# A change to a kernel

A Trainium2 kernel in raw Bass. Each change is traced through the code before it is run; then its result is given, and at the end why.

## The inputs

From the reference program:

~~~python
kernel_name = 'mk_adj_preln_d1_adj_256_38f256'
_drawn_inputs = setup_inputs
def setup_inputs(seed: int = 0):
    np.random.seed(seed)
    _w = jnp.asarray
    def _rec_inputs():
        import jax
        import jax.numpy as jnp
        _gk = jax.random.key(seed)
        x = -0.0005207 + 1.001 * jax.random.normal(jax.random.fold_in(_gk, 1), (8192, 256), jnp.float32)
        _w = (1.0 + jnp.arange(8192, dtype=jnp.float32)) ** -0.5
        _w = _w / _w.mean()
        _pij = jnp.clip(0.000488281 * _w[:, None] * _w[None, :], 0.0, 1.0)
        _a = jax.random.uniform(jax.random.fold_in(_gk, 2), (8192, 8192)) < _pij
        _a = jnp.logical_or(_a, jnp.eye(8192, dtype=bool))
        _af = _a.astype(jnp.float32)
        adj = _af
        return x, adj
    x, adj = _rec_inputs()
    def _L0_gnn_setup():
        import jax, jax.numpy as jnp
        import numpy as np
        N = 8192
        F = 256
        NEG_INF = -9000000000000000.0
        ALPHA = 0.2
        THRESH = 1e-06
        key = jax.random.key(seed)
        k1, k2, k3, k4 = jax.random.split(key, 4)
        x = jax.random.normal(k1, (N, F), jnp.float32)
        h0 = jax.random.normal(k2, (N, F), jnp.float32)
        limit = float(np.sqrt(6.0 / (2 * F + 1)) * 1.414)
        a = jax.random.uniform(k3, (2 * F, 1), jnp.float32, -limit, limit)
        temp = jnp.zeros((5,), jnp.float32)
        adj = jax.random.bernoulli(k4, 0.005, (N, N)).astype(jnp.float32)
        adj = jnp.maximum(adj, jnp.eye(N, dtype=jnp.float32))
        return {'x': x, 'h0': h0, 'a': a, 'temp': temp, 'adj': adj, 'l': 1}
    _L0_gnn_all = _L0_gnn_setup()
    _L0_gnn_in = {k: v for k, v in _L0_gnn_all.items() if k in ('h0', 'a', 'temp', )}
    del _L0_gnn_all
    return {
        "x": x,
        "adj": adj,
        "L0_gnn_h0": _L0_gnn_in["h0"],
        "L0_gnn_a": _L0_gnn_in["a"],
        "L0_gnn_temp": _L0_gnn_in["temp"],
    }
def setup_inputs(seed=0):
    import zlib
    import numpy as np
    out = dict(_drawn_inputs(seed))
    spreads = {'L0_gnn_temp': (0.0, 0.8)}
    factors = {}
    for name, (base, spread) in spreads.items():
        noise = np.random.default_rng([zlib.crc32(name.encode()), seed]).standard_normal(out[name].shape)
        drawn = base * np.exp(spread * noise) if base else spread * noise
        out[name] = jnp.asarray(drawn.astype(out[name].dtype))
    for name, factor in factors.items():
        out[name] = (out[name] * factor).astype(out[name].dtype)
    return out
~~~

## The kernel

This version passes the check below. Parts that the changes do not touch are left out, as marked.

~~~python
import concourse.bass as bass
from concourse import mybir
from contextlib import ExitStack
fp32 = mybir.dt.float32
i32 = mybir.dt.int32
bf16 = mybir.dt.bfloat16
ALU = mybir.AluOpType
ACT = mybir.ActivationFunctionType
AX = mybir.AxisListType
def adj_preln_kernel(nc, x, adj, h0, a, temp, out):
    N, F = x.shape
    P = 128
    NT = N // P
# ... lines 14 to 28 left out
    RING = 4
# ... lines 30 to 35 left out
    FW = 512
# ... lines 37 to 47 left out
    with ctx:
# ... lines 49 to 96 left out
        R = sb("R", [P, 6 * CW + 2 * CB * AUG + AUG])
# ... lines 98 to 114 left out
        KF = KS1 * F
        W2F = W2[:].rearrange("p u n -> p (u n)")
        RINGS = [(R[:, 0:KF] if v == 0 else W2F[:, (v - 1) * KF:v * KF]).rearrange("p (k f) -> p k f", k=KS1) for v in range(RING)]
        XR, H0R, FR, OR = (R[:, KF + i * RING * F:KF + (i + 1) * RING * F].rearrange("p (v f) -> p v f", v=RING) for i in range(4))
        RWR = R[:, KF + 4 * RING * F:KF + 4 * RING * F + RING * P].rearrange("p (v e) -> p v e", v=RING)
        TR = R[:, KF + 4 * RING * F + RING * P:KF + 4 * RING * F + RING * P + 2 * F].rearrange("p (u f) -> p u f", u=2)
# ... lines 121 to 168 left out
        IDT = sb("IDT", [P, RING], i32)
        IDR = sb("IDR", [P, RING, KR], i32)
        WSR = sb("WSR", [P, RING, KR])
# ... lines 172 to 212 left out
        TP = [pb(f"TP{u}", [P, CW]) for u in range(2)]
        ACCS = [pb(f"ACC{u}", [P, 2 * F])[:, 0:F] for u in range(2)]
        ACC = ACCS[0]
        MISC = pb("MISC", [P, 4 * P])
# ... lines 217 to 220 left out
        TURN = TP[1][:, FW:FW + P]
# ... lines 222 to 265 left out
        def at_least(eng, s, v):
            if not (isinstance(v, int) and v <= 0):
# ... lines 268 to 358 left out
        def prepare_scalar(act):
# ... lines 360 to 363 left out
            for g in range(NG):
# ... lines 365 to 374 left out
                for c in (2 * g, 2 * g + 1):
# ... lines 376 to 379 left out
                    nc.scalar.copy(HTB[c % 2], BUILD[c % 2]).then_inc(turn_copied, 1)
# ... lines 381 to 412 left out
        def prepare_vector(dve):
# ... lines 414 to 460 left out
            for g in range(NG):
# ... lines 462 to 468 left out
                if g == 2:
                    own = Steps(dve, self_step, 0, 2)
                    dve.wait_ge(diag_loaded, 16)
                    own(nc.vector.tensor_scalar(SELF[:], SELF[:], 0.0, None, ALU.is_gt))
                    own(nc.vector.tensor_scalar(SELF2[:], SELF[:], 2 * NEG, -NEG, ALU.mult, ALU.add))
                    nc.vector.tensor_tensor(DROP[:], DROP[:], SELF[:], ALU.mult).then_inc(tables_set, 1)
                    own.end()
# ... lines 476 to 502 left out
        acc0_ready = sem("acc0_ready")
        row0_made = sem("row0_made")
# ... lines 505 to 537 left out
        LISTED = 20 + 2 * (NT // 8)
        def turns(eng, body, head, stop, last, between=None):
# ... lines 540 to 550 left out
        def blocks_at(t):
            if isinstance(t, int) and t < HEAD:
                return [(2 * (t - 2), t - 2), (2 * (t - 2) + 1, NT - XB + t - 2)] if t >= 2 else []
            return [(t + XB - 2, t - 2)] if not isinstance(t, int) or t <= FIRST else []
# ... lines 555 to 605 left out
        def first_sync(sp):
            prepare_sync(sp)
            def body(t, q, u, live):
                if isinstance(t, int) and t == NS - 1:
                    sp.wait_ge(row0_made, 1)
                    sp.dma_start(feat_d[0:P, :], F0).then_inc(row0_kept, 16)
                if live(2):
                    ts, qs, us = earlier(t, q, u, 2)
                    if isinstance(ts, int) and ts == 1:
                        sp.wait_ge(prod_ready, 3)
                    else:
                        at_least(sp, feat_made, ts - 1)
                    sp.dma_start(HTS[:, us], haug_d[bass.ds(ts * P + P, P), :]).then_inc(own_h_loaded[us], 16)
                def load_block(i, at, w):
                    at_least(sp, turned0, i - 1)
                    sp.dma_start(SCB[:, w], sc_d[:, bass.ds(at, P)]).then_inc(scb_loaded[w], 16)
                if isinstance(t, int) and t <= HEAD:
                    if t < 2:
                        load_block(t, (NT - XB if t else 0) * P, t)
                    elif t < HEAD - 1:
                        for i, j in blocks_at(t + 1):
                            load_block(i, j * P, i % 2)
                    elif t == HEAD - 1:
                        for i in (2 * XB, 2 * XB + 1):
                            load_block(i, (i - XB) * P, i % 2)
                    else:
                        load_block(t + XB, t * P, u)
                else:
                    if not isinstance(t, int) or t < FIRST:
                        load_block(t + XB, t * P, u)
                if isinstance(t, int) and 2 <= t < HEAD:
                    for k in ((0, 1) if t == 2 else (t - 2,) if t > 3 else ()):
                        if t > 3:
                            sp.wait_ge(prod_ready, t - 1)
                        sp.dma_start(HX[:, k % 2], haug_d[(NT - XB + k) * P:(NT - XB + k + 1) * P, 0:F]).then_inc(hx_loaded[k % 2], 16)
                if live(4):
                    ts, qs, us = earlier(t, q, u, 4)
                    sp.wait_ge(feat_made, ts + 1)
                    sp.dma_start(feat_d[bass.ds(ts * P + P, P), :], FTS[:, us]).then_inc(feat_kept[us], 16)
                if live(-4):
                    for h in range(2):
                        sp.wait_ge(sg_ready[u][h], q + 2)
                        sp.dma_start(W2[:, u, half(h)], adj[bass.ds(t * P + 5 * P, P), half(h)]).then_inc(adj_loaded[u][h], 16)
# ... lines 649 to 680 left out
        def first_scalar(act):
            prepare_scalar(act)
            def weights(t, q, u):
# ... lines 684 to 688 left out
                nc.scalar.copy(SW[:, bass.ds(t + 1, 1)], WS[:, u, K:K + 1]).then_inc(sums_ready, 1)
                diagonals(act, t + 1, u, WS[:, u], diag_begun, diag_ready)
                nc.scalar.copy(WGT[:, bass.ds(t + 1, 1)].rearrange("p a k -> p (a k)"), WS[:, u, 0:KR])
                nc.scalar.copy(IDX[:, bass.ds(t + 1, 1)].rearrange("p a k -> p (a k)"), IDS[:, u])
                nc.scalar.copy(JT[:, bass.ds(t + 1, 1)], IDT[:, u:u + 1])
                act.wait_ge(sums_ready, t + 1)
                nc.scalar.copy(ZQ[:, bass.ds(t + 1, 1)].rearrange("p a k -> p (a k)"), msm[:, u, 2:4]).then_inc(lists_kept, 1)
# ... lines 696 to 705 left out
            def keep0(i, w):
                act.wait_ge(turned0, i + 1)
                nc.scalar.copy(PTB[:, w], TURN).then_inc(ptb_ready, 1)
# ... lines 709 to 723 left out
            def body(t, q, u):
                first_half(t, q, u)
                keep0(t + XB - 2, u)
                weights(t - 2, q - 1, u)
                signs(act, t + 2, q + 1, u, 1)
                edge_weights(t, u)
                weigh0(t + XB - 1, t - 1, q + XB // 2 - 1 + u, 1 - u)
# ... lines 731 to 734 left out
            nc.scalar.copy(f2t[:], BUILD[0][0:NT, 0:P]).then_inc(turn_copied, 1)
# ... lines 736 to 758 left out
        def first_gpsimd(pool):
            prepare_gpsimd(pool)
            def body(t, q, u, live):
                pool.wait_ge(ctl_ready, t + 1)
                pool.wait_ge(prod_ready, t + 1)
                gather_slots(pool, t + 1, G[:, u], IDS[:, u], haug_d, AUG, gathered[u], bounds_check=N - 1, oob_is_err=False)
                pool.wait_ge(tail_ready, t + 1)
                pool.sem_inc(tail_begun, 1)
                gather_tail(pool, G[:, u], IDT[:, u:u + 1], haug_d, AUG, gathered[u], bounds_check=N - 1, oob_is_err=False)
# ... lines 768 to 776 left out
            pool.wait_ge(lists_kept, RING)
# ... lines 778 to 788 left out
        def first_tensor(pe):
# ... lines 790 to 804 left out
            def turn0(i, w):
                pe.wait_ge(sq0_made, 2 * i + 2)
                nc.tensor.transpose(TURN, SCB[:, w], ident[:]).then_inc(turned0, 1)
# ... lines 808 to 816 left out
            def body(t, q, u, live, blocks=1):
                tb, qb, ub = earlier(t, q, u, 2)
                if blocks == 2:
                    turn0(2 * t - 4, 0)
                elif blocks:
                    turn0(t + XB - 2, u)
                if live(2):
                    pe.wait_ge(parts_ready, tb + 1)
                    nc.tensor.matmul(MOV[:, 0:K], RT[:, ub], M24[:], start=True, stop=False)
                    nc.tensor.matmul(MOV[:, 0:KR], ident[:], U[:], start=False, stop=True).then_inc(moved, 1)
                if live(-1):
                    fold(pe, t + 1, q + u, 1 - u, NB // 2, NB)
                if blocks == 2:
                    product0(2 * t - 4, 0, t, q, u)
                    turn0(2 * t - 3, 1)
                elif blocks:
                    product0(t + XB - 2, u, t, q, u)
                if live(2):
                    pe.wait_ge(w_made, tb + 1)
                    nc.tensor.matmul(SPW, RE[:, ub], WS[:, ub, 0:K], start=True, stop=True).then_inc(w_spread, 1)
                    slots = slots_of(pe, tb + 1)
                    pe.wait_ge(diag_begun, tb + 1)
                    first_products(pe, slots, ub, G[:, ub])
                if live(0):
                    pe.wait_ge(counts_ready, t + 1)
                    nc.tensor.matmul(SUMS[:, 0:KC], ONESB[:], RC[:], start=True, stop=True)
                    nc.tensor.matmul(SUMS[:, KC:2 * KC], TRI[:], RC[:], start=True, stop=True).then_inc(sums_made, 1)
                    if live(-2):
                        fold(pe, t + 2, q + 1, u, 0, NB // 4)
                    pe.wait_ge(edges_ready, t + 1)
                    nc.tensor.matmul(SPR, RE[:, u], ED[:], start=True, stop=True).then_inc(spread, 1)
                    if live(-2):
                        fold(pe, t + 2, q + 1, u, NB // 4, NB // 2)
                if blocks == 2:
                    extra0(2 * t - 3, q, u)
                if live(2):
                    pe.wait_ge(diag_ready, tb + 1)
                    pe.wait_ge(rw_ready, tb + 1)
                    other_products(pe, slots, ub, G[:, ub], RW[:, ub], prod_ready)
            pe.sem_inc(prod_ready, 2)
# ... lines 857 to 879 left out
        def first_vector(dve):
# ... lines 881 to 884 left out
            keep = Steps(dve, list_step, 0, LISTED)
            def body(t, q, u, live):
                last = t - NS if isinstance(t, int) else -1
                on, on_b, on_c = (live(l) for l in (0, 2, 3))
                tb, qb, ub = earlier(t, q, u, 2)
                tc, qc, uc = earlier(t, q, u, 3)
                kk = K if isinstance(t, int) and t < HEAD else KL
                soon = isinstance(t, int) and t < RING - 1
                per = 29 + 4 * (kk > 16) + soon
                A_ = Steps(dve, s1_step, (t * 33 if kk > 16 else t * 29 + 4 * HEAD) + (min(t, RING - 1) if kk > 16 else RING - 1), per)
# ... lines 895 to 1022 left out
                if on:
# ... lines 1024 to 1048 left out
                    dve.sem_inc(ctl_ready, 1)
# ... lines 1050 to 1072 left out
            def arrivals():
                key = [lkey[:, 1], lkey[:, 0]]
                keep(ts(key[0], CTL[:, :, 0], 16.0, None, ALU.mult))
                for t, k1 in SOON.items():
                    keep.mark(ts(key[1][:, t:t + 1], key[0][:, t:t + 1], 16.0 * (k1 + 1), 0.0, ALU.subtract, ALU.max))
                keep.mark(nc.vector.memset(key[0][:, 0:1], 0.0))
                keep.need()
                for t in SOON:
                    keep.mark(stt(key[0][:, t:t + 1], key[0][:, t:t + 1], 16.0 * (S0 + 1), key[1][:, t:t + 1], ALU.min, ALU.add))
                keep.need()
                for i in range(4):
                    gap = RING << i
                    keep.mark(tt(key[1][:, gap:NT], key[0][:, gap:NT], key[0][:, 0:NT - gap], ALU.add))
                    keep(nc.vector.tensor_copy(key[1][:, 0:gap], key[0][:, 0:gap]))
                    key.reverse()
                nc.vector.tensor_copy(ARR[:], key[0])
                keep(stt(lkey[:, 2], FLG[:], 0.0, ONE_R[:], ALU.is_gt, ALU.mult, accum_out=ksm[:, 3:4]))
                nc.vector.tensor_copy(COUNT[:], ksm[:, 3:4])
                keep(tt(lkey[:, 1], lkey[:, 2], back[:], ALU.mult))
            def dense_tiles(i0, i1):
                for i in range(i0, i1):
                    a_, b_ = 1 - i % 2, i % 2
                    keep(mx(lkey[:, 2, 8 * i:8 * i + 8], lkey[:, a_]))
                    keep(swap(lkey[:, b_], lkey[:, 2, 8 * i:8 * i + 8], lkey[:, a_], 0.0))
                if i1 == NT // 8:
                    keep(ts(lkey[:, 0], lkey[:, 2], -1.0, float(NT), ALU.mult, ALU.add))
                    keep.mark(ts(LIST[:], lkey[:, 0], float(NT - 1), None, ALU.min))
                    keep.end()
# ... lines 1101 to 1191 left out
        def each_dense(eng, body, before=None, after=None):
# ... lines 1193 to 1220 left out
            def body(n):
                d = tile_of(sp, n)
                sp.wait_ge(a_free, n + 1)
                sp.wait_ge(early, 16 * EARLY)
                sp.dma_start(F2B, f2_d.rearrange("t p -> (t p)").rearrange("(one n) -> one n", one=1).broadcast_to([P, N])).then_inc(f2b_loaded, 16)
                for c in range(2 * CP):
                    sp.dma_start(A[:, c * CW:(c + 1) * CW], adj[bass.ds(d * P, P), c * CW:(c + 1) * CW]).then_inc(a_loaded, 16)
                sp.wait_ge(feat_free, n + 1)
                sp.dma_start(HT, haug_d[bass.ds(d * P, P), :]).then_inc(ht_loaded, 16)
                with sp.Fori(0, CP) as c2:
                    for u in range(2):
                        sp.wait_ge(mm_done[u], n * CP + c2 + 1)
                        sp.dma_start(HB[:, u], haug_c[bass.ds(2 * c2 + u, 1)].rearrange("c p b f -> (c p) b f")).then_inc(hb_loaded[u], 16)
            each_dense(sp, body, lambda: meet(sp, 1), lambda: meet(sp, 2))
        def dense_scalar(act):
            def before():
                meet(act, 1)
                act.sem_inc(a_free, 1)
            def body(n):
                d = tile_of(act, n)
                for c2 in range(CP):
                    for u in range(2):
                        act.wait_ge(att_step, 2 * (n * CP + c2) + u + 1)
                        act.wait_ge(a_loaded, 2 * CP * (16 * n + 16))
                        nc.scalar.activation(SGD[:, u], chunk(A, c2, u), ACT.Sign, scale=2.0 ** 100, bias=ABOVE[:]).then_inc(sgn_ready, 1)
                act.wait_ge(max_ready, n + 1)
                def score(c2, u):
                    nc.scalar.activation(SC[:, u], chunk(A, c2, u), ACT.Identity, bias=F1[:, bass.ds(d, 1)]).then_inc(sc_ready, 1)
                def weigh(c2, u):
                    cc = n * CP + c2
                    act.wait_ge(tp_done[u], cc + 1)
                    act.wait_ge(lr_ready, 2 * cc + u + 1)
                    nc.scalar.activation(PC[:, u], SC[:, u], ACT.Exp,
                                         bias=dsm[:, 1:2], accum_out=Zc[:, bass.ds(2 * c2 + u, 1)]).then_inc(pc_ready, 1)
                    act.wait_ge(pc_ready, 2 * cc + u + 1)
                    nc.scalar.activation(SQJ[:, u], PC[:, u], ACT.Square,
                                         accum_out=Qc[:, bass.ds(2 * c2 + u, 1)]).then_inc(sq_done, 1)
                ahead(act, n, score, weigh)
                act.drain().then_inc(a_free, 1)
            each_dense(act, body, before, lambda: meet(act, 2))
        def dense_vector(dve):
            def before():
                meet(dve, 1)
                for u in range(2):
                    dve.sem_inc(att_step, 1)
                    dve.sem_inc(pt_free[u], 1)
                    dve.sem_inc(pt_ready[u], 1)
                dve.sem_inc(acc_free, 1)
                dve.sem_inc(feat_free, 1)
            def body(n):
                d = tile_of(dve, n)
                with dve.Fori(0, CP) as c2:
                    for u in range(2):
                        cc = n * CP + c2
                        dve.wait_ge(f2b_loaded, 16 * n + 16)
                        dve.wait_ge(sgn_ready, 2 * cc + u + 1)
                        nc.vector.scalar_tensor_tensor(chunk(A, c2, u), SGD[:, u], NEG, chunk(F2B, c2, u), ALU.mult, ALU.min).then_inc(att_step, 1)
                        dve.wait_ge(att_step, 2 * cc + u + 3)
                        nc.vector.reduce_max(Mc[:, bass.ds(2 * c2 + u, 1)], chunk(A, c2, u), AX.X)
                step = Steps(dve, d_step, n * 14, 14)
                step(dve.drain())
                step(nc.vector.reduce_max(dsm[:, 10:11], Mc[:], AX.X))
                step(nc.vector.tensor_scalar(dsm[:, 11:12], F1[:, bass.ds(d, 1)], dsm[:, 10:11], None, ALU.add))
                step(nc.vector.scalar_tensor_tensor(dsm[:, 0:1], dsm[:, 11:12], ALPHA, dsm[:, 11:12], ALU.mult, ALU.max))
                nc.vector.tensor_scalar_mul(dsm[:, 1:2], dsm[:, 0:1], -1.0).then_inc(max_ready, 1)
                def leak(c2, u):
                    dve.wait_ge(sc_ready, 2 * (n * CP + c2) + u + 1)
                    nc.vector.scalar_tensor_tensor(SC[:, u], SC[:, u], ALPHA, SC[:, u], ALU.mult, ALU.max).then_inc(lr_ready, 1)
                def turned(c2, u):
                    cc = n * CP + c2
                    dve.wait_ge(pt_free[u], cc + 1)
                    dve.wait_ge(tp_done[u], cc + 2)
                    nc.vector.tensor_copy(PT[:, u], TP[u][:]).then_inc(pt_ready[u], 1)
                ahead(dve, n, leak, turned)
                dve.wait_ge(sq_done, (n + 1) * 2 * CP)
                step(nc.vector.reduce_sum(dsm[:, 2:3], Zc[:], AX.X))
                step(nc.vector.reciprocal(dsm[:, 3:4], dsm[:, 2:3]))
                step(nc.vector.reduce_sum(dsm[:, 4:5], Qc[:], AX.X))
                step(nc.vector.tensor_tensor(dsm[:, 5:6], dsm[:, 4:5], dsm[:, 3:4], ALU.mult))
                step(nc.vector.scalar_tensor_tensor(dsm[:, 6:7], dsm[:, 5:6], 0.5, dsm[:, 3:4], ALU.mult, ALU.mult))
                nc.vector.tensor_copy(INVZ[:, bass.ds(d, 1)], dsm[:, 3:4])
                step(nc.vector.tensor_copy(ROWS[:, bass.ds(d, 1)], dsm[:, 6:7]))
                dve.wait_ge(ht_loaded, 16 * n + 16)
                dve.wait_ge(acc_ready, n + 1)
                last = feat_steps(step, ACC, HT[:, 0:F], dsm[:, 3:4], dsm[:, 6:7], dsm[:, 7:8], T0[:], FT)
                last.then_inc(feat_ready, 1)
                dve.wait_ge(feat_ready, n + 1)
                dve.sem_inc(acc_free, 1)
                step.end()
            each_dense(dve, body, before, lambda: meet(dve, 2))
        def dense_gpsimd(pool):
            def body(n):
                d = tile_of(pool, n)
                with pool.Fori(0, CP) as c2:
                    for u in range(2):
                        cc = n * CP + c2
                        pool.wait_ge(pt_ready[u], cc + 2)
                        pool.dma_start(pt_d[bass.ds(n, 1), :, bass.ds((2 * c2 + u) * CW, CW)].rearrange("n p c -> (n p) c"),
                                       PT[:, u]).then_inc(pt_stored[u], 16)
                        pool.wait_ge(pt_stored[u], cc * 16 + 16)
                        pool.wait_ge(mm_done[u], cc + 2)
                        pool.sem_inc(pt_free[u], 1)
                pool.wait_ge(feat_ready, n + 1)
                pool.dma_start(feat_d[bass.ds(d * P, P), :], FT).then_inc(feat_stored, 16)
                pool.wait_ge(feat_stored, 16 * n + 16)
                pool.sem_inc(feat_free, 1)
            each_dense(pool, body, lambda: meet(pool, 1), lambda: meet(pool, 2))
        def dense_tensor(pe):
            def before():
                meet(pe, 1)
                for u in range(2):
                    pe.sem_inc(mm_done[u], 1)
                    pe.sem_inc(tp_done[u], 1)
            def body(n):
                pe.wait_ge(acc_free, n + 1)
                nc.tensor.matmul(ACC, zeros[:], a_row[:, 0:F], start=True, stop=False)
                def turn(c2, u):
                    cc = n * CP + c2
                    pe.wait_ge(pt_ready[u], cc + 1)
                    pe.wait_ge(pc_ready, 2 * cc + u + 1)
                    for b in range(CB):
                        ins = nc.tensor.transpose(TP[u][:, b * P:(b + 1) * P], PC[:, u, b * P:(b + 1) * P], ident[:])
                    ins.then_inc(tp_done[u], 1)
                def multiply(c2, u):
                    cc = n * CP + c2
                    pe.wait_ge(pt_ready[u], cc + 2)
                    pe.wait_ge(hb_loaded[u], 16 * cc + 16)
                    for b in range(CB):
                        ins = nc.tensor.matmul(ACC, PT[:, u, b * P:(b + 1) * P], HB[:, u, b, 0:F], start=False, stop=False)
                    ins.then_inc(mm_done[u], 1)
                ahead(pe, n, turn, multiply)
                nc.tensor.matmul(ACC, zeros[:], a_row[:, 0:F], start=False, stop=True).then_inc(acc_ready, 1)
            each_dense(pe, body, before, lambda: meet(pe, 2))
        def out_steps(step, acc, xr, fr, h0r, invz, rows, s, t, o, products=None):
            step(nc.vector.scalar_tensor_tensor(s[:, 0:1], rows, coe[:, 1:2], one_c0[:, 0:1], ALU.mult, ALU.add))
            step(nc.vector.tensor_tensor(s[:, 1:2], s[:, 0:1], coe[:, 3:4], ALU.mult))
            step(nc.vector.tensor_tensor(s[:, 1:2], coe[:, 1:2], s[:, 1:2], ALU.subtract))
            step(nc.vector.tensor_tensor(s[:, 1:2], s[:, 1:2], invz, ALU.mult))
            step(nc.vector.scalar_tensor_tensor(t, fr, s[:, 0:1], xr, ALU.mult, ALU.add))
            step(nc.vector.scalar_tensor_tensor(t, h0r, one_c0[:, 1:2], t, ALU.mult, ALU.add))
            if products:
                products[2].wait_ge(products[0], products[1])
            return nc.vector.scalar_tensor_tensor(o, acc, s[:, 1:2], t, ALU.mult, ALU.add)
        SGF = SG[:].rearrange("p u w -> p (u w)").bitcast(fp32)
        PT2 = SGF[:, 0:2 * CW].rearrange("p (u c) -> p u c", u=2)
        FB2 = SGF[:, 2 * CW:2 * CW + 2 * CB * F].rearrange("p (u b f) -> p u b f", u=2, b=CB)
        XD, H0D, FD, OD = (SGF[:, 2 * CW + 2 * CB * F + i * F:2 * CW + 2 * CB * F + (i + 1) * F] for i in range(4))
        ACC2 = OWNB[:, 0:F]
        OWN = KF + 4 * RING * F + RING * P + 2 * F
        PTR = R[:, OWN:OWN + RING * P].rearrange("p (v e) -> p v e", v=RING)
        TD, OD0 = (R[:, OWN + RING * P + i * F:OWN + RING * P + (i + 1) * F] for i in range(2))
        PTT = OD0.rearrange("p (u e) -> p u e", u=2)
        ACC3 = MISC[:, 0:F]
        p2_loaded = [sem(f"p2_loaded{u}") for u in range(2)]
        p2_used = [sem(f"p2_used{u}") for u in range(2)]
        own_loaded = sem("own_loaded")
        weighed2 = sem("weighed2")
        turned2 = sem("turned2")
        kept2 = sem("kept2")
        acc2_ready = sem("acc2_ready")
        acc2_free = sem("acc2_free")
        e_step = sem("e_step")
        out_ready = sem("out_ready")
        out_stored = sem("out_stored")
        own_free = sem("own_free")
        out_placed = sem("out_placed")
        t2_loaded = [sem(f"t2_loaded{v}") for v in range(RING)]
        staged = sem("staged")
        gathered2 = [sem(f"gathered2{v}") for v in range(RING)]
        diag2_begun = sem("diag2_begun")
        diag2_ready = sem("diag2_ready")
        prod2_ready = sem("prod2_ready")
        s4_step = sem("s4_step")
        out_made = sem("out_made")
        out_kept = [sem(f"out_kept{v}") for v in range(RING)]
        S0A, S1A = SELF, SELF2
        def ring_turns(eng, body, rounds, lag):
            for t in range(RING * rounds):
                body(t, 0, t, lambda l: 0 <= t - l < NT)
            with eng.Fori(rounds, NT // RING) as r:
                for v in range(RING):
                    body(RING * r + v, r, v, lambda l: True)
            for t in range(NT, NT + lag):
                body(t, t // RING, t % RING, lambda l: 0 <= t - l < NT)
        def ring_earlier(t, r, v, l):
            return t - l, r - (l + RING - 1 - v) // RING, (v - l) % RING
        def second_sync(sp):
            def body(t, r, v, live):
                if live(0):
                    sp.wait_ge(out_made, t - 3 + RING)
                    sp.dma_start(XR[:, v], x[bass.ds(t * P, P), :]).then_inc(t2_loaded[v], 16)
                    sp.dma_start(H0R[:, v], h0[bass.ds(t * P, P), :]).then_inc(t2_loaded[v], 16)
                    sp.dma_start(FR[:, v], feat_d[bass.ds(t * P, P), :]).then_inc(t2_loaded[v], 16)
# ... lines 1414 to 1419 stand in the diff
                        sp.wait_ge(out_made, ts_ + 1 + RING)
                        sp.dma_start(out[bass.ds(ts_ * P, P), :], OR[:, vs]).then_inc(out_kept[vs], 16)
            def dense(n):
                d = tile_of(sp, n)
                sp.wait_ge(own_free, n + 1)
                sp.dma_start(XD, x[bass.ds(d * P, P), :]).then_inc(own_loaded, 16)
                sp.dma_start(H0D, h0[bass.ds(d * P, P), :]).then_inc(own_loaded, 16)
                sp.dma_start(FD, feat_d[bass.ds(d * P, P), :]).then_inc(own_loaded, 16)
                with sp.Fori(0, CP) as c2:
                    for u in range(2):
                        sp.wait_ge(p2_used[u], n * CP + c2 + 1)
                        sp.dma_start(PT2[:, u], pt_d[bass.ds(n, 1), :, bass.ds((2 * c2 + u) * CW, CW)].rearrange("n p c -> (n p) c")).then_inc(p2_loaded[u], 16)
                        sp.dma_start(FB2[:, u], feat_c[bass.ds(2 * c2 + u, 1)].rearrange("c p b f -> (c p) b f")).then_inc(p2_loaded[u], 16)
                sp.wait_ge(out_ready, n + 1)
                sp.dma_start(dense_d[bass.ds(n * P, P), :], OD).then_inc(out_stored, 16)
                sp.wait_ge(out_stored, 16 * n + 16)
                sp.sem_inc(own_free, 1)
            def place(n):
                d = tile_of(sp, n)
                sp.dma_start(out[bass.ds(d * P, P), :], dense_d[bass.ds(n * P, P), :]).then_inc(out_placed, 16)
                sp.wait_ge(out_placed, 16 * n + 16)
                sp.sem_inc(own_free, 1)
            sp.sem_inc(own_free, 1)
            each_dense(sp, dense)
            sp.wait_ge(prod_ready, NS + 2)
            ring_turns(sp, body, 1, 3)
            sp.wait_ge(row0_made, 2)
            sp.dma_start(out[0:P, :], OD0).then_inc(row0_kept, 16)
            sp.wait_ge(row0_kept, 32)
            for v in range(RING):
# ... lines 1450 to 1463 stand in the diff
                if isinstance(t, int) and t == 0:
                    return
                pool.wait_ge(staged, t + 1)
                if isinstance(t, int):
                    other_gathers(t)
                else:
                    gather_slots(pool, t, RINGS[v], IDR[:, v], feat_d, F, gathered2[v])
                gather_tail(pool, RINGS[v], IDT[:, v:v + 1], feat_d, F, gathered2[v])
            def gather(t, k, arrived):
                pool.indirect_dma_start(out=RINGS[t][:, k], out_offset=None, in_=feat_d,
                                        in_offset=bass.IndirectOffsetOnAxis(ap=IDR[:, t, k:k + 1], axis=0)).then_inc(arrived, 16)
            def other_gathers(t):
                slots = slots_of(pool, t)
                for k in range(S0):
                    with pool.If(slots > k + 1):
                        gather(t, k, gathered2[t])
                for k in range(SOON[t], KR, 2):
                    with pool.If(slots > k + 1):
                        gather(t, k, gathered2[t])
                        gather(t, k + 1, gathered2[t])
            def dense(n):
                pool.wait_ge(staged, RING)
                for t, k1 in SOON.items():
                    for k in range(S0, k1):
                        gather(t, k, early)
                pool.wait_ge(early, 16 * EARLY * n + 32 * EARLY)
            each_dense(pool, dense)
            for u in range(2):
# ... lines 1492 to 1512 stand in the diff
                pe.wait_ge(acc2_free, n + 1)
                nc.tensor.matmul(ACC2, zeros[:], a_row[:, 0:F], start=True, stop=False)
                with pe.Fori(0, CP) as c2:
                    for u in range(2):
                        cc = n * CP + c2
                        pe.wait_ge(p2_loaded[u], 32 * cc + 32)
                        for b in range(CB):
                            ins = nc.tensor.matmul(ACC2, PT2[:, u, b * P:(b + 1) * P], FB2[:, u, b], start=False, stop=False)
                        ins.then_inc(p2_used[u], 1)
                nc.tensor.matmul(ACC2, zeros[:], a_row[:, 0:F], start=False, stop=True).then_inc(acc2_ready, 1)
            for u in range(2):
                pe.sem_inc(p2_used[u], 1)
            pe.wait_ge(prod_ready, NS + 2)
            pe.sem_inc(prod2_ready, RING)
            each_dense(pe, dense)
# ... lines 1528 to 1533 stand in the diff
            def coefs():
                step = Steps(dve, s4_step, 0, 5)
                nc.vector.memset(SW[:, 0:1], 0.0)
                step(nc.vector.tensor_scalar(S0A[:], ROWS[:], coe[:, 1:2], one_c0[:, 0:1], ALU.mult, ALU.add))
                step(nc.vector.tensor_scalar(S1A[:], S0A[:], coe[:, 3:4], -1.0, ALU.mult, ALU.mult))
                step(nc.vector.scalar_tensor_tensor(S1A[:], S1A[:], coe[:, 1:2], INVZ[:], ALU.add, ALU.mult))
                step(nc.vector.tensor_tensor(SW[:], S1A[:], SW[:], ALU.mult))
                step(nc.vector.tensor_tensor(S0A[:], S0A[:], SW[:], ALU.add))
                step.end()
            def stage(t, v):
                dve.wait_ge(prod2_ready, t - 3 + RING)
                nc.vector.tensor_scalar(RWR[:, v], IOTA1[:], ROWE[:, bass.ds(t, 1)], WE[:, bass.ds(t, 1)], ALU.is_equal, ALU.mult)
                nc.vector.tensor_scalar(IDR[:, v], IDX[:, bass.ds(t, 1)].rearrange("p a k -> p (a k)"), float(N - 1), None, ALU.min)
                nc.vector.tensor_scalar(IDT[:, v:v + 1], JT[:, bass.ds(t, 1)], float(N - 1), None, ALU.min)
                nc.vector.tensor_copy(WSR[:, v], WGT[:, bass.ds(t, 1)].rearrange("p a k -> p (a k)")).then_inc(staged, 1)
            def finish(t, r, v):
                step = Steps(dve, s4_step, t * 2 + 5, 2)
                first = isinstance(t, int) and t == 0
                part = TD if first else TR[:, v % 2]
                dve.wait_ge(t2_loaded[v], 64 * r + 64)
                step(nc.vector.scalar_tensor_tensor(part, FR[:, v], S0A[:, bass.ds(t, 1)], XR[:, v], ALU.mult, ALU.add))
                step.mark(nc.vector.scalar_tensor_tensor(part, H0R[:, v], one_c0[:, 1:2], part, ALU.mult, ALU.add))
                at_least(dve, out_kept[v], 16 * r)
                dve.wait_ge(prod2_ready, t + 1 + RING)
                step.need()
                if first:
                    dve.sem_inc(out_made, 1)
                else:
                    nc.vector.scalar_tensor_tensor(OR[:, v], ACCS[v % 2], S1A[:, bass.ds(t, 1)], TR[:, v % 2], ALU.mult, ALU.add).then_inc(out_made, 1)
                step.end()
            def body(t, r, v, live):
                if live(0):
                    stage(t, v)
                if isinstance(t, int) and t == 1:
                    coefs()
                if isinstance(t, int) and t == 3:
                    each_dense(dve, dense)
                if live(3):
                    finish(*ring_earlier(t, r, v, 3))
            def dense(n):
                d = tile_of(dve, n)
                step = Steps(dve, e_step, n * 7, 7)
                nc.vector.tensor_copy(dsm[:, 3:4], INVZ[:, bass.ds(d, 1)])
                step(nc.vector.tensor_copy(dsm[:, 6:7], ROWS[:, bass.ds(d, 1)]))
                dve.wait_ge(own_loaded, 48 * n + 48)
                dve.wait_ge(acc2_ready, n + 1)
                last = out_steps(step, ACC2, XD, FD, H0D, dsm[:, 3:4], dsm[:, 6:7], dsm[:, 8:10], T0[:], OD)
                last.then_inc(out_ready, 1)
                dve.wait_ge(out_ready, n + 1)
                dve.sem_inc(acc2_free, 1)
                step.end()
            dve.sem_inc(acc2_free, 1)
            dve.wait_ge(feat_made, NS)
            dve.sem_inc(out_made, RING)
            ring_turns(dve, body, 1, 3)
            dve.wait_ge(acc0_ready, 2)
            nc.vector.scalar_tensor_tensor(OD0, ACC3, S1A[:, 0:1], TD, ALU.mult, ALU.add).then_inc(row0_made, 1)
        with nc.Block() as block:
            @block.sync
            def _(sp):
                first_sync(sp)
                dense_sync(sp)
                second_sync(sp)
            @block.scalar
            def _(act):
                first_scalar(act)
                dense_scalar(act)
                second_scalar(act)
            @block.gpsimd
            def _(pool):
                first_gpsimd(pool)
                dense_gpsimd(pool)
                second_gpsimd(pool)
            @block.tensor
            def _(pe):
                first_tensor(pe)
                dense_tensor(pe)
                second_tensor(pe)
            @block.vector
            def _(dve):
                first_vector(dve)
                dense_vector(dve)
                second_vector(dve)
_INS = ['x', 'adj', 'L0_gnn_h0', 'L0_gnn_a', 'L0_gnn_temp']
_OUTS = [((8192, 256), 'float32')]
def kernel(**inputs):
    import numpy as _np
    import concourse.bacc as _bacc
    from concourse import mybir as _mybir
    from concourse.bass_utils import run_bass_kernel_spmd as _run
    nc = _bacc.Bacc("TRN2", target_bir_lowering=False, num_devices=1)
    arrays, args = {}, []
    for name in _INS:
        v = _np.ascontiguousarray(inputs[name])
        arrays[f"in_{name}_dram"] = v
        args.append(nc.dram_tensor(f"in_{name}_dram", v.shape, _mybir.dt.from_np(v.dtype), kind="ExternalInput").ap())
    for i, (shape, dtype) in enumerate(_OUTS):
        dt = _mybir.dt.from_np(_np.dtype(dtype))
        args.append(nc.dram_tensor(f"out_{i}_dram", shape, dt, kind="ExternalOutput").ap())
    adj_preln_kernel(nc, *args)
    r = _run(nc, [arrays], core_ids=[0])
    return r.results[0]["out_0_dram"]
~~~

## The check

Each version is built for the chip and then run in the instruction-level simulator with its race detector on. The run must end, and the outputs must be finite and agree with the reference within bounds. A version can fail by a data race, a semaphore race, a deadlock, NaN or inf, wrong values, a read of memory that it has not written, or a refusal by the build. The simulator fills memory that was never written with NaN and refuses most reads of bytes that still belong to an earlier tile. The race detector takes semaphore waits and drains, with what follows from them, as order. Queue order serves between TensorE's matmuls and transposes, except in the row-tile case below; on another engine it does not order a compute instruction's write after an earlier compute instruction's read, whatever the distance. It also counts as data races, when nothing orders them, two engines on one PSUM bank and 32-partition quadrant, reads included; two matmuls from different row tiles of one tiling mode into one bank and quadrant; and two Pool instructions in which different Q7 cores both read or both write the same 16 partitions, the cores being counted from each operand's start partition. A wait on an engine's compute instruction covers its earlier compute instructions. Most reads of SBUF or PSUM bytes last written under another tensor's name are refused, padding included.

## Change 1, to the kernel above

~~~diff
--- before.py
+++ after.py
@@ -1414,6 +1414,8 @@
                     sp.dma_start(PTR[:, v], sc_d[:, bass.ds(t * P, P)]).then_inc(t2_loaded[v], 16)
                 if live(3):
                     ts_, rs, vs = ring_earlier(t, r, v, 3)
+                    if isinstance(t, int) and t == NT:
+                        sp.sem_inc(t2_loaded[0], 64)
                     if isinstance(ts_, int) and ts_ == 0:
                         sp.sem_inc(out_kept[vs], 16)
                     else:
@@ -1450,14 +1452,20 @@
                 sp.wait_ge(out_kept[v], 16 * (NT // RING))
             each_dense(sp, place)
         def second_scalar(act):
-            def body(t, r, v, live):
+            def weigh(t, r, v):
                 act.wait_ge(t2_loaded[v], 64 * r + 64)
                 nc.scalar.activation(PTR[:, v], PTR[:, v], ACT.Exp, bias=M0[:, 17:18]).then_inc(weighed2, 1)
+            def keep(t, v):
+                act.wait_ge(turned2, t + 1)
+                nc.scalar.copy(PTT[:, v % 2], TURN).then_inc(kept2, 1)
+            def body(t, r, v, live):
+                weigh(*ring_earlier(t, r, v, -1))
                 act.wait_ge(staged, t + 1)
                 act.wait_ge(prod2_ready, t - 1 + RING)
-                act.wait_ge(turned2, t + 1)
-                nc.scalar.copy(PTT[:, v % 2], TURN).then_inc(kept2, 1)
                 diagonals(act, t, v % 2, WSR[:, v], diag2_begun, diag2_ready)
+                keep(t + 1, v + 1)
+            weigh(0, 0, 0)
+            keep(0, 0)
             ring_turns(act, body, 0, 0)
         def second_gpsimd(pool):
             def body(t, r, v, live):
@@ -1492,21 +1500,22 @@
                 pool.wait_ge(feat_kept[u], 16 * ((NS + 1 - u) // 2))
             ring_turns(pool, body, 1, 0)
         def second_tensor(pe):
-            def body(t, r, v, live):
-                pe.wait_ge(t2_loaded[v], 64 * r + 64)
+            def turn(t, v):
                 pe.wait_ge(weighed2, t + 1)
                 nc.tensor.transpose(TURN, PTR[:, v], ident[:]).then_inc(turned2, 1)
+            def body(t, r, v, live):
+                pe.wait_ge(kept2, t + 1)
+                own = nc.tensor.matmul(ACC3, PTT[:, v % 2], FR[:, v], start=False, stop=False)
                 if isinstance(t, int) and t == 0:
-                    pe.wait_ge(kept2, t + 1)
-                    nc.tensor.matmul(ACC3, PTT[:, v % 2], FR[:, v], start=False, stop=False).then_inc(prod2_ready, 1)
+                    own.then_inc(prod2_ready, 1)
+                    turn(t + 1, v + 1)
                     return
                 slots = slots_of(pe, t)
                 pe.wait_ge(diag2_begun, t + 1)
                 pe.wait_ge(out_made, t - 1 + RING)
                 pe.wait_ge(gathered2[v], pe.value_load(ARR[0:1, bass.ds(t, 1)], min_val=16, max_val=16 * KS1 * NT))
                 first_products(pe, slots, v % 2, RINGS[v])
-                pe.wait_ge(kept2, t + 1)
-                nc.tensor.matmul(ACC3, PTT[:, v % 2], FR[:, v], start=False, stop=False)
+                turn(t + 1, (v + 1) % RING)
                 pe.wait_ge(diag2_ready, t + 1)
                 other_products(pe, slots, v % 2, RINGS[v], RWR[:, v], prod2_ready)
             def dense(n):
@@ -1528,6 +1537,7 @@
             pe.wait_ge(feat_made, NS)
             nc.tensor.matmul(ACC3, zeros[:], a_row[:, 0:F], start=True, stop=False)
             pe.wait_ge(early, 16 * EARLY)
+            turn(0, 0)
             ring_turns(pe, body, 1, 0)
             nc.tensor.matmul(ACC3, zeros[:], a_row[:, 0:F], start=False, stop=True).then_inc(acc0_ready, 1)
         def second_vector(dve):
~~~

### Trace

1. The hunks in order.
 - Sync: at t == NT, `sp.sem_inc(t2_loaded[0], 64)` is added.
 - Scalar: `weigh` (Exp in place on PTR) runs one turn ahead. `keep` (TURN to PTT, `kept2`) runs at the end of the body for t+1. Both get a prologue for tile 0.
 - Tensor: `turn` (transpose of PTR into TURN, `turned2`) is moved to t+1, between the first and other products. The ACC3 product moves to the head of the body. The direct wait on `t2_loaded[v]` is gone.
 - Tensor tail: `turn(0, 0)` is added before the ring.
 - Sizes: N = 8192, so NT = 64; RING = 4, F = 256, P = 128.

2. Sync, the value. Four DMAs per tile give 64 per slot use: XR, H0R, FR and PTR. Slot 0 is used by t = 0, 4, ..., 60, so it reaches 16 × 64 = 1024. The Scalar queue at t = 63 calls `ring_earlier(63, 15, 3, -1)`: t = 64, r = 15 − (−1)//4 = 16, slot 0. Its wait is 64 × 16 + 64 = 1088. The added 64 gives exactly 1088, so that wait is met.

3. Could the 64 satisfy an older wait on `t2_loaded[0]` early? The last real one is 1024, for tile 60. At t = 63 Sync handles ts_ = 60 and waits `out_made` ≥ 60 + 1 + 4 = 65. `sem_inc(out_made, RING)` plus one per finish puts 65 after finish(60). Finish(60) itself waited `t2_loaded[0]` ≥ 1024 and `prod2_ready` ≥ 65. That product needed `kept2` ≥ 61, hence the Scalar weigh(60) too. The increment at t = 64 follows all of these, so it is ordered.

4. Other indices of `ring_earlier(..., -1)`: v = 0, 1, 2 give (2−v)//4 = 0 and slots 1, 2, 3; v = 3 gives r + 1 and slot 0. For `keep(t + 1, v + 1)`, v = 3 passes 4, used only as `v % 2` = 0, equal to (t+1) % 2. On Tensor, `turn(t + 1, (v + 1) % RING)` wraps properly, and the t = 0 branch passes slot 1.

5. Does the prologue deadlock? Scalar weigh(0) needs load 0, which needs `out_made` ≥ 1, given by the Vector queue's `sem_inc(out_made, RING)`. Keep(0) needs turn(0), which needs weighed2 ≥ 1 and, before it, `early`. In its `dense` body the Pool side needs `staged` ≥ RING. Stage(3) waits `prod2_ready` ≥ 4, supplied by `pe.sem_inc(prod2_ready, RING)`. None of these depends on Scalar's ring body, so keep(0) proceeds.

6. First trips. Tensor body 0: `kept2` ≥ 1, the ACC3 product, `prod2_ready` = 5, then turn(1), which needs weighed2 ≥ 2. Scalar body 0 starts with weigh(1), whose load needs `out_made` ≥ 2, already 4. Scalar body 3 weighs tile 4, whose load needs `out_made` ≥ 5, that is finish(0), which needs `prod2_ready` ≥ 5. In general weigh(t+1) needs finish(t−3), whose product is behind. No cycle forms.

7. Middle trip, t = 20: is the removed Tensor wait on `t2_loaded` missed? FR[:, 0] is read after `kept2` ≥ 21. Scalar's keep(20) follows weigh(20), which waited `t2_loaded[0]` ≥ 64·5 + 64 = 384, the full count, FR's DMA included. Covered through Scalar.

8. Middle trip, TURN and PTT. Turn(21) overwrites TURN after the Tensor queue's wait `kept2` ≥ 21, so keep(20) has read it. Keep(21) writes PTT[:, 1], last read by the product of 19. It waits `turned2` ≥ 22; turn(21) comes behind that product in the Tensor queue, where the Trainium skill (TensorE: Matmul & The Clock Gate) states that matmuls complete in program order. PTT[:, 1] is free. PTR[:, 1] is reloaded for 25 only after finish(21), hence after turn(21).

9. The last trip, t = 63. Scalar: weigh(64) on PTR[:, 0], a re-exponentiation of old finite weights; then diagonals(63); then `keep(64, 4)`, which waits `turned2` ≥ 65 and copies TURN into PTT[:, 0]. Tensor body(63): `kept2` ≥ 64, product, first products, turn(64) (weighed2 ≥ 65), other products, ring ends, final `matmul(ACC3, ...).then_inc(acc0_ready, 1)`. So the surplus turn and keep really run.

10. What shares PTT? `PTT = OD0.rearrange("p (u e) -> p u e", u=2)`, so PTT[:, 0] is OD0[:, 0:128]. After its ring the Vector queue runs `dve.wait_ge(acc0_ready, 2)` and writes OD0 in full, 256 columns. Does anything order keep(64) against this write? Only a wait for `kept2` ≥ 65, or for some later increment on a Scalar compute instruction or on or behind a Scalar drain, would. The Tensor queue's greatest wait on `kept2` is 64, in body(63). Its `diag2_ready` wait concerns diagonals(63), which Scalar issues before keep(64).

11. Other possible links: finish(63) waits `prod2_ready` and `t2_loaded`, neither raised by keep(64). Nothing follows `ring_turns(act, body, 0, 0)` in `second_scalar`. In the other direction, keep(64) waits only on turn(64), which precedes `acc0_ready`, so it is not ordered after the Vector write either. Scalar's copy and Vector's `scalar_tensor_tensor` both write OD0[:, 0:128] unordered. Sync's `dma_start(out[0:P, :], OD0)` after `row0_made` ≥ 2 reads the same bytes, also unordered with the copy.

12. Was this so before? The old last keep was tile 63 into PTT[:, 1], and Tensor waited `kept2` ≥ 64 before the product that precedes `acc0_ready`. It was ordered. The extra copy is what has no waiter.

13. PSUM: TURN and ACC3 are in different tensors (TP[1] columns 512 on, and MISC). The surplus copy reads TURN's bank, and after turn(64) the Tensor queue writes only the ACC tensors. New operands are of the same kinds as before, so the build has nothing new to refuse.

14. Weighing: steady state, counts and termination hold. The overrun iteration leaves keep(64) writing half of OD0 with no order against the Vector write of output row block 0 or its store. The missing order exists on every schedule, though actual corruption would depend on timing. The forecast is a data race on OD0/PTT at the end of the second pass.

Verdict before the run: it fails with a data race (chance of passing: 4 in 100).

### Result

The version failed with a data race.

~~~text
RaceCondition: Single-core race (core 0)
WRITE(R) without proper synchronization with prior op WRITE(R) which is Activation instruction #1585, but this WRITE is only synchronized with Activation instructions through #1584.
Prior Instruction I-2614 : ACT TensorCopy wait:S[turned2]>=R[Activation_tmp_2434] out=[dt.float32@R_set+10240:[[10632, 128], [1, 128]]] in=[dt.float32@TP1_set+512:[[1024, 128], [1, 128]]]  update:S[kept2]++1
Current Instruction I-9786 : DVE TensorScalarPtr wait:S[acc0_ready]>=2 out=[dt.float32@R_set+10240:[[10632, 128], [1, 256]]] in=[dt.float32@MISC_set:[[512, 128], [1, 256]], dt.float32@SELF2_set:[[64, 128], [1, 1]], dt.float32@R_set+9984:[[10632, 128], [1, 256]]] op0=AluOpType.mult reverse0=False op1=AluOpType.add reverse1=False apply_transpose=False is_tensor_scalar_addr=False is_scalar_tensor_tensor=True is_tensor_tensor_scan=False negate_second_output=False  update:S[row0_made]++1
~~~

## Trying a fix

Steps 9 to 11 found this fault. The prior write, `R_set+10240`, 128 columns, is the surplus `keep(64, 4)` into PTT[:, 0]; the current one, 256 columns, is Vector's OD0 write. Its `acc0_ready` wait covers Activation only through #1584, and the copy is #1585. `kept2` ≥ 65 supplies the order.

~~~diff
--- before.py
+++ after.py
@@ -1598,4 +1598,5 @@
             ring_turns(dve, body, 1, 3)
             dve.wait_ge(acc0_ready, 2)
+            dve.wait_ge(kept2, NT + 1)
             nc.vector.scalar_tensor_tensor(OD0, ACC3, S1A[:, 0:1], TD, ALU.mult, ALU.add).then_inc(row0_made, 1)
         with nc.Block() as block:
~~~

`kept2` rises once for each of tiles 0 to 64, so `NT + 1` = 65 is reached exactly and includes the surplus copy. Vector's write then follows it, and so does Sync's store behind `row0_made`. That copy needs `turned2` ≥ 65 and the extra load count, neither of which needs the OD0 write, so no cycle forms. The remaining risk is a fault near the end that the race hid; the surplus tile itself enters no product. Chance of passing: 93 in 100.

The patched version passed the check.

The run confirms that the wait for `kept2` ≥ 65 orders Vector's write of `OD0`, and with it the store, and that no hidden fault shows in the simulator; the patched version was not run on a chip. The patch cures the fault and keeps the run-ahead; only the `OD0` write and what follows it gain a wait. The same wait in the Tensor queue, before the closing `ACC3` matmul, would also serve.

## Why change 1 failed

The rule is from the Trainium skill's architecture page: engines run in parallel, and unsynchronised access to the same memory is a real hazard. Before the change the last keep was tile 63's, and Tensor's `kept2` ≥ 64 ahead of `acc0_ready` covered every keep. A chip is exposed: a copy that lands between Vector's write and the store's read would put tile 60's re-exponentiated weights over half the columns of output rows 0 to 127. That timing was not run.

The trace in hindsight. The forecast of the trace was right. Step 10 decided it, with step 9, and both hold: the surplus keep runs, and the greatest `kept2` wait is 64 of 65. The recount holds: 16 × 64 + 64 = 1088 on `t2_loaded[0]`, `out_made` 65 before Sync's increment, 384 for tile 20. The message confirms the write pair of step 11. The unordered store named there comes from the same missing wait, and the patched version does not have it. The pass of the patched version also bears out, for the simulator, steps 3 and 5 to 8 on the early increment, deadlock, the removed Tensor wait and the reuse of `TURN`. Step 13 on what the Tensor queue writes after turn(64) rests partly on `other_products`, which is left out.

To carry over. When a stage is moved one turn ahead without a guard on the last trip, list what the surplus trip reads and writes, under every alias of those buffers. Check that each later write of those bytes, and each later read of what it wrote, is ordered after the surplus trip, for example by a wait for its count (here 65, not 64) or through another engine that has such a wait.
